# A change to a kernel

A Trainium2 kernel in raw Bass. Each change is traced through the code before it is run; then its result is given, and at the end why.

## The inputs

The reference program's inputs, by name, type and shape:

~~~text
x: float32 [2048, 64]
adj: int32 [2048, 2048]
L0_gnn_W: float32 [64, 64]
L0_gnn_a: float32 [128, 1]
L1_gnn_W: float32 [64, 64]
L1_gnn_a: float32 [128, 1]
L2_gnn_W: float32 [2, 64, 64]
L2_gnn_lin_w: float32 [2, 128, 32]
L2_gnn_lin_b: float32 [2, 32]
L2_gnn_attn: float32 [2, 32, 1]
L2_gnn_mlp_w: float32 [192, 64]
L2_gnn_mlp_b: float32 [64]
L3_gnn_w_k: float32 [64, 8]
L3_gnn_w_q: float32 [64, 8]
~~~

## The kernel

This version passes the check below. Parts that the changes do not touch are left out, as marked.

~~~python
import math
from contextlib import ExitStack
import concourse.bass as bass
from concourse import mybir
P = 128
N = 2048
F = 64
NB = N // P
CH = 1024
NCH = N // CH
CB = CH // P
HB = CB // 2
BANK = 512
U = 4
GAT = 4
# ... lines 16 to 24 left out
FIX = GAT
# ... lines 26 to 31 left out
CONST = {}
_at = 0
for _name, _width in (("ident", P), ("center", P), ("half", 2), ("lwT", 2 * P), ("atv", 2), ("lbv", 2),
                      ("av", GAT * 2), ("pick", 2), ("wt", GAT * 2 * (F + 2)), ("win", WIN), ("wTt", GAT * P)):
# ... lines 36 to 39 left out
LATE = {"mw": (0, 3 * P), "wkq": (3 * P, 4 * EMB), "mb": (3 * P + 4 * EMB, 1),
        "restore": (3 * P + 4 * EMB + 1, P)}
LATE_WIDTH = 4 * P + 4 * EMB + 1
def program(nc, xT_d, cst_d, late_d, adjT_d, out_d):
# ... lines 44 to 47 left out
    with ctx:
# ... lines 49 to 52 left out
        def sem(name):
            return ctx.enter_context(nc.semaphore(name))
# ... lines 55 to 67 left out
        def const(name):
            if name in LATE:
                at, width = LATE[name]
                return late[:, at:at + width]
            at, width = CONST[name]
            return cst[:, at:at + width]
        ident, center, pick = const("ident"), const("center"), const("pick")
        wt = const("wt").rearrange("p (l k) -> p l k", l=GAT)
        wt4 = const("wt").rearrange("p (l h f) -> p l h f", l=GAT, h=2)
        half = const("half")
# ... lines 78 to 80 left out
        wTt = const("wTt")[0:F].rearrange("p (l k) -> p l k", l=GAT)
        av = const("av")[0:F].rearrange("p (l t) -> p l t", l=GAT)
# ... lines 83 to 95 left out
        hq = sb("hq", [P, NCH, BANK])
# ... lines 97 to 107 left out
        sq = sb("sq", [P, NCH, BANK])
# ... lines 109 to 125 left out
        nvs = sb("nvs", [P, GAT])
        nvb = sb("nvb", [P, GAT])
# ... lines 128 to 131 left out
        ff = sb("ff", [P, NB])
# ... lines 133 to 143 left out
        sT = sq[:, 1, :]
        seed = sb("seed", [P, 2])
        cg = h0
        Y = [t[:] for t in Wh]
        recB = [hq[:, c, :] for c in range(NCH)]
        z = [sS[:], sq[:, 0, :]]
        X = [ps(f"X{k}", [P, CH]) for k in range(2)]
        PROD = [ps(f"PROD{k}", [P, BANK]) for k in range(2)]
        S = ps("S", [P, BANK])
        M = ps("M", [P, BANK])
        EA = [M, S]
        EB = PROD
# ... lines 156 to 172 left out
        d_psum = sem("d_psum")
        sq_ready = sem("sq_ready")
        g_ready = sem("g_ready")
        h_ready = sem("h_ready")
        var_psum = sem("var_psum")
# ... lines 178 to 214 left out
        rec_ready = sem("rec_ready")
        rec_psum = sem("rec_psum")
        om_ready = sem("om_ready")
        t_ready = sem("t_ready")
        rp_ready = sem("rp_ready")
        e_ready = sem("e_ready")
        mlp_psum = sem("mlp_psum")
        c2_psum = sem("c2_psum")
        cg_ready = sem("cg_ready")
        sq2_ready = sem("sq2_ready")
# ... lines 225 to 230 stand in the diff
        top_scores = sem("top_scores")
        top_read = sem("top_read")
        part_scores = sem("part_scores")
        part_read = sem("part_read")
        m3_ready = sem("m3_ready")
        mrow_psum = sem("mrow_psum")
        mrow_ready = sem("mrow_ready")
        s_ready = sem("s_ready")
        a_masked = sem("a_masked")
        a_ready = sem("a_ready")
# ... lines 241 to 252 left out
        PART = [M, S, PROD[1]]
# ... lines 254 to 260 left out
        def back(n):
            return PROD[0][:] if n == 0 else (X[0][:, BANK:CH], M[:])[n % 2]
# ... lines 263 to 277 left out
        def blocks(c, hh):
            return slice(CB * c + HB * hh, CB * c + HB * (hh + 1))
        def bank(c, hh):
            return (EA, EB)[hh][c]
        def shift_bank(l, q):
            if l == 0 and q >= 2:
                return (PROD[1], M)[q - 2][:]
            return X[q // 2][:, (q % 2) * BANK:(q % 2 + 1) * BANK]
        def row_bank(n, hh):
            if n < NCH:
                return bank(n % 2, hh)
            return (X[1][:, 0:BANK] if n % 2 == 0 else M, EB[n % 2])[hh]
        def slot(n):
            return stage[:, SLOT_OF[n], :] if SLOT_OF[n] < 8 else aB[:, CH:N].bitcast(i32)
        def uses(n):
            return sum(1 for m in range(n + 1) if SLOT_OF[m] == SLOT_OF[n])
        def by_dve(n):
            return n < NB and n % 3 == 0
        def copies_by_dve(n):
            return sum(1 for m in range(n + 1) if by_dve(m))
        def copies_by_act(n):
# ... lines 299 to 304 stand in the diff
            return slice(F * hh, F * (hh + 1))
        def cols(c):
            return slice(c * CH, (c + 1) * CH)
        def half_cols(c, hh):
            return slice(c * CH + hh * BANK, c * CH + (hh + 1) * BANK)
        @block.sync
        def _(sp):
            sp.dma_start(cst[:, 0:FIRST], cst_d[:, 0:FIRST]).then_inc(ld_c, 16)
            sp.dma_start(x[:], xT_d.rearrange("c p n -> p c n")).then_inc(ld_x, 16)
            for n in range(NCH * NB):
# ... lines 315 to 329 left out
        def _(pool):
# ... lines 331 to 341 left out
            def inverse_root(dst, src):
                n_root[0] += 1
                pool.wait_ge(var_ready, n_root[0])
                pool.tensor_tensor(dst, src, mhalf[:], ALU.pow).then_inc(r_ready, 1)
            def below_one(c):
                pool.tensor_scalar(xq[:, c, :], x[:, c, :], -1.0, None, ALU.add).then_inc(xq_ready, 1)
            def mix_terms(c):
                pool.wait_ge(h0_ready, c + 1)
                pool.tensor_scalar(xq[:, c, :], h0[:, c, :], SLOPE, -(1 - SLOPE), ALU.mult, ALU.add).then_inc(xq_ready, 1)
# ... lines 351 to 357 left out
                below_one(c)
            for lf in (1, 2):
                for c in range(NCH):
                    inverse_root(part_of(rr, c), part_of(var, c))
                    if lf == 1:
                        pool.wait_ge(x_new, c + 1)
                        below_one(c)
            for c in range(NCH):
                mix_terms(c)
            pool.wait_ge(reachsq_ready, 1)
# ... lines 368 to 380 stand in the diff
                act.activation(row3[:], EB[n % 2][:].bitcast(bf16)[0:PARTS, :], ACT.Copy).then_inc(wrow_ready, 1)
            def w_broadcast(n):
                c = n % 2
                act.wait_ge(wB_psum, n + 1)
                for hh in range(2):
                    act.activation(wB[:, half_cols(c, hh)], row_bank(n, hh)[:], ACT.Copy).then_inc(wB_ready, 1)
            def shift_rows(l, lo, hi):
                act.wait_ge(nv_param, 1 + l // 3)
                for q in range(lo, hi):
                    act.wait_ge(nv_psum, 4 * l + q + 1)
                    act.activation(aB[:, q * BANK:(q + 1) * BANK], shift_bank(l, q),
                                   ACT.Identity, bias=nvb[:, l:l + 1], scale=nvs[:, l:l + 1]).then_inc(nv_ready, 1)
# ... lines 393 to 402 left out
            def sum_copy(l, c):
                act.wait_ge(p_free, (NCH * l + c + 1) * NB // 2)
                act.activation(sS[:], S[:], ACT.Copy).then_inc(s_copied, 1)
                act.wait_ge(prod_done, NCH * l + c + 1)
                act.activation(pS, PROD[c][:], ACT.Copy).then_inc(p_copied, 1)
            def elu_exp(l, c):
# ... lines 409 to 414 left out
                elif n == 7:
                    act.wait_ge(mlp_psum, 1)
                if l < 2:
                    ins = act.activation(eo, om, ACT.Exp)
                else:
                    ins = act.activation(eo, om, ACT.Exp, bias=lnS[:, 0:1])
                ins.then_inc(e_ready, 1)
            def feature_squares():
                act.wait_ge(h0_ready, NCH)
                act.activation(g[:].rearrange("p c n -> p (c n)"), Wh[0][:].rearrange("p b f -> p (b f)"),
# ... lines 425 to 437 stand in the diff
                b, part = n % NB, cols(n // NB)
                act.wait_ge(adj_ready, n + 1)
                act.activation(adj[:, b, part], nadj[:, b, part], ACT.Identity, bias=1.0,
                               saturate=False).then_inc(adj8_act, 1)
            adjacency8(1)
            adjacency8(2)
            w_row(0)
            w_broadcast(0)
            adjacency8(4)
            adjacency8(5)
# ... lines 448 to 452 left out
            for l in range(GAT):
# ... lines 454 to 473 left out
                for k in range(NB):
# ... lines 475 to 481 left out
                    if k == 11 and l == 3:
                        square(2 * GAT - 2)
# ... lines 484 to 493 left out
            def max_rows(c):
                act.wait_ge(mrow_psum, c + 1)
                act.activation(KQ[KPAD:KROWS, c, 0, :], PROD[1][:].bitcast(bf16)[KPAD:KROWS, :], ACT.Copy).then_inc(mrow_ready, 1)
# ... lines 497 to 499 left out
            def totals_copy(c):
                act.wait_ge(q_psum, c + 1)
                if c:
                    act.wait_ge(rowsum_psum, c)
                act.activation(sT, PROD[c][:], ACT.Copy).then_inc(rowsum_ready, 1)
            def reciprocal_copy(c):
                act.wait_ge(rowrec_psum, c + 1)
                act.activation(recB[c], (M, X[0])[c][:, 0:BANK], ACT.Copy).then_inc(recB_ready, 1)
            def turned(n):
                act.wait_ge(zT_psum, n + 1)
                q, c = n // NCH, n % NCH
                new = Y[q % 2][:, CB * c:CB * (c + 1), :].rearrange("p (h b) f -> p b h f", h=2)
                act.activation(new, back(n).rearrange("p (b h f) -> p b h f", b=HB, h=2),
                               ACT.Copy).then_inc(y_ready, 1)
# ... lines 514 to 520 stand in the diff
                if k == LOW_AT + 2:
                    max_rows(1)
            for k in range(NB):
                attention(NB + k)
                if k == 2:
                    totals_copy(0)
                if k == 8:
                    reciprocal_copy(0)
                if k == 14:
                    turned(0)
            totals_copy(1)
# ... lines 532 to 535 left out
        def _(pe):
            pe.wait_ge(consts, N_C)
            pe.wait_ge(ld_c, 16)
            for l in range(2):
# ... lines 540 to 542 left out
                last = pe.matmul(X[0][:, 8 + l:9 + l], lbv[:, l:l + 1].broadcast_to([32, P]), atv[:, l:l + 1],
                                 start=True, stop=True)
            last.then_inc(pe_prep, 1)
            def repeat(bank_of, count):
                for _ in range(count):
                    pe.matmul(bank_of[:, 0:BANK], bigI[:], nadj[:, 0, 0:BANK], start=True, stop=True)
            def centre(n):
                out = EB[n % 2][:]
                if n < 2:
                    pe.matmul(out, center, x[:, n, :], start=True, stop=True).then_inc(d_psum, 1)
                elif n % 2 == 0:
                    pe.wait_ge(p_copied, n - 1)
                    pe.wait_ge(x_new, n - 1)
                    pe.matmul(out, center, x[:, 0, :], start=True, stop=True).then_inc(d_psum, 1)
                else:
                    pe.wait_ge(rp_ready, n - 1)
                    pe.matmul(out, center, rp, start=False, stop=False)
                    pe.wait_ge(e_ready, n - 1)
                    pe.matmul(out, center, eo, start=False, stop=True).then_inc(d_psum, 1)
            def centre_old(n):
# ... lines 563 to 576 stand in the diff
                if lf < 3:
                    pe.wait_ge(g_ready, n + 1)
                    pe.wait_ge(var_ready, n + 1)
                else:
                    pe.wait_ge(h_ready, c + 1)
                width = 2 * (F + 2)
                for bb in range(HB):
                    last = pe.matmul(bank(c, bb // 2)[:, (bb % 2) * width:(bb % 2 + 1) * width],
                                     src[:, c, bb * P:(bb + 1) * P], wt[:, lf, :], start=True, stop=True)
                last.then_inc(wh_psum, 1)
            def w_rows(n):
                c = n % 2
                pe.wait_ge(w3_ready, n + 1)
                for b in range(CB):
                    last = pe.transpose(EB[c][:].bitcast(bf16)[0:PARTS, b * P:(b + 1) * P], w3[:, CB * c + b, :], identb[:])
# ... lines 592 to 598 left out
            def root_broadcast(c):
                pe.wait_ge(wB_ready, 2 * (4 + c + 1))
                for b in range(CB):
                    hh, bb = b // HB, b % HB
                    col = rr[:, CB * c + b:CB * c + b + 1].broadcast_to([P, F])
                    last = pe.matmul(EB[c][feat(hh), bb * P:(bb + 1) * P], col, ident, start=True, stop=True)
                last.then_inc(rb_psum, 1)
            def reach_row():
                pe.wait_ge(vext_ready, 1)
                pe.wait_ge(p_copied, 5)
                pe.transpose(PROD[0][0:2, 0:P], vext[:], ident).then_inc(vrow_psum, 1)
            def reach_spread():
                pe.wait_ge(diag_ready, 1)
                pe.matmul(PROD[0][:, 0:2], onef2[:], diag2[:], start=True, stop=True).then_inc(range_psum, 1)
            def early_levels(l, lo, hi):
                pe.wait_ge(level_ready, 2 * l)
                pe.wait_ge(wh_ready, 2 * (2 * l + 1))
                for jb in range(lo, hi):
                    for q in range(4):
                        pe.matmul(M[WIN * q:WIN * (q + 1), :], level[:, jb, :],
                                  adj[:, jb, q * BANK:(q + 1) * BANK], start=jb == 0, stop=False)
            def top_levels(l):
                pe.wait_ge(level_ready, 2 * l + 1)
                pe.wait_ge(wB_ready, 2 * (2 * l + 1))
                for jb in range(CB if l else 0, NB):
                    if l == 0:
                        chunk_levels(0, jb)
                        continue
                    for q in range(4):
                        last = pe.matmul(M[WIN * q:WIN * (q + 1), :], level[:, jb, :],
                                         adj[:, jb, q * BANK:(q + 1) * BANK], start=jb == 0, stop=jb == NB - 1)
# ... lines 630 to 633 left out
                elif l:
                    repeat(X[0], 4)
                else:
                    for hh in range(2):
                        repeat(X[1][:, hh * BANK:(hh + 1) * BANK], 1)
                shift_products(l, 0, 4 if l else 2)
            def chunk_levels(c, jb):
                if by_dve(NB * c + jb):
                    pe.wait_ge(adj8_dve, copies_by_dve(NB * c + jb))
                else:
                    pe.wait_ge(adj8_act, copies_by_act(NB * c + jb))
                for q in range(2 * c, 2 * c + 2):
                    last = pe.matmul(M[WIN * q:WIN * (q + 1), :], level[:, jb, :],
                                     adj[:, jb, q * BANK:(q + 1) * BANK], start=jb == 0, stop=jb == NB - 1)
                if jb == NB - 1:
                    last.then_inc(top_psum, 1)
            def shift_products(l, lo, hi):
# ... lines 651 to 653 left out
                for q in range(lo, hi):
                    rows = slice(WIN * q, WIN * (q + 1))
# ... lines 656 to 664 left out
            def products(l, c, k):
                t = NB * (NCH * l + c) + k
                pe.wait_ge(p_ready, t + 1)
                for hh in range(2):
                    last = pe.matmul(PROD[c][feat(hh), :], Wh[l % 2][:, k, :], prob[:, t % U, hh * BANK:(hh + 1) * BANK],
# ... lines 670 to 674 left out
            def sums(l, c, k):
# ... lines 676 to 683 left out
                for strip in range(4):
                    tile, hh = t - 1 + strip // 2, strip % 2
                    src = acc[c] if tile == t - 1 and k - 1 in added(c_all) else prob[:, tile % U, :]
                    last = pe.matmul(S[32 * strip:32 * strip + 32, :], onesf[:, 0:32],
                                     src[:, hh * BANK:(hh + 1) * BANK], start=k == first_sum(c_all),
                                     stop=k == NB - 1)
                last.then_inc(p_free, 1)
            def total(l, c):
                pe.wait_ge(s_copied, NCH * l + c + 1)
                for bb in range(HB):
                    last = pe.matmul(EA[c][:, 2 * bb:2 * bb + 2], sS[:, bb * P:(bb + 1) * P], pick, start=True, stop=True)
                last.then_inc(sum_psum, 1)
            def reciprocal_rows(l, c):
                pe.wait_ge(rec_ready, NCH * l + c + 1)
                for bb in range(HB):
                    for hh in range(2):
                        col = rec8[:, 2 * bb + hh:2 * bb + hh + 1].broadcast_to([P, F])
                        last = pe.matmul(EA[c][feat(hh), bb * P:(bb + 1) * P], col, ident, start=True, stop=True)
                last.then_inc(rec_psum, 1)
            def mlp(c):
                n = NCH * 3 + c
                pe.wait_ge(ld_late, 16)
                pe.wait_ge(p_copied, n + 1)
                for k, src in enumerate((h0, h1)):
                    pe.matmul(EB[c][:], mw[:, k, :], src[:, c, :], start=k == 0, stop=False)
                pe.wait_ge(t_ready, n + 1)
                pe.matmul(EB[c][:], mw[:, 2, :], tb, start=False, stop=False)
                pe.wait_ge(e_ready, n + 1)
                pe.matmul(EB[c][:], mw[:, 2, :], eo, start=False, stop=True).then_inc(mlp_psum, 1)
            def centre_mlp(c):
                pe.wait_ge(x_new, 2 * 2 + c + 1)
# ... lines 715 to 726 stand in the diff
                last.then_inc(kq_psum, 1)
            def first_turn(c):
                for bb in range(HB):
                    last = pe.transpose(M[:, bb * P:(bb + 1) * P], cg[:, c, bb * P:(bb + 1) * P], ident)
                last.then_inc(y0_psum, 1)
            def key_rows(c):
                pe.wait_ge(kst_ready, c + 1)
                for t, st in ((1, Qst), (0, Kst)):
                    for b in range(CB):
                        last = pe.transpose(bank(c, t)[:].bitcast(bf16)[0:KROWS, b * P:(b + 1) * P], st[:, b, :], identb[:])
# ... lines 737 to 743 left out
            for l in range(GAT):
# ... lines 745 to 750 left out
            pe.matmul(X[1][:, 0:FIX], onesf[0:F, 0:1].broadcast_to([F, P]), wsq[:], start=True,
# ... lines 752 to 757 left out
            for l in range(GAT):
# ... lines 759 to 761 left out
                repeat(M, 17 if l else 8)
# ... lines 763 to 768 left out
                for c in range(NCH):
                    for p in range(NB // 2):
# ... lines 771 to 780 left out
                        if l == 0 and c == 0:
# ... lines 782 to 789 left out
                            for jb in range(4 + k if p else 2, 6 + k if p < 6 else 0):
                                chunk_levels(1, jb)
# ... lines 792 to 826 left out
                        else:
# ... lines 828 to 831 left out
                            if p == 5:
                                variances(6)
                                centre_again(0)
                            if p == 6:
                                keys(0)
                if l == 3:
                    repeat(X[0], 2)
# ... lines 839 to 841 left out
                if l < 2:
# ... lines 843 to 850 left out
                    repeat(X[0], 2)
                if l == 2:
# ... lines 853 to 856 left out
                    repeat(X[0], 4)
            def key_block(c, t, b, side=slice(0, P)):
                return slice(0, KPAD), c, t, slice(b * P + side.start, b * P + side.stop)
            def top_score(s):
                cs, b = s // CB, s % CB
                if s >= 2:
                    pe.wait_ge(top_read, s - 1)
                for hh in range(2):
                    last = pe.matmul(X[s % 2][:, hh * BANK:(hh + 1) * BANK], KQ[key_block(0, 0, b)],
                                     KQ[0:KPAD, cs, 1, hh * BANK:(hh + 1) * BANK], start=True, stop=True)
                last.then_inc(top_scores, 1)
            def part_score(h):
                b, q = h // 4, h % 4
                if h >= 3:
                    pe.wait_ge(part_read, h - 2)
                for side in range(2):
                    last = pe.matmul(PART[h % 3][feat(side), :], KQ[key_block(1, 0, b, feat(side))],
                                     KQ[0:KPAD, q // 2, 1, (q % 2) * BANK:(q % 2 + 1) * BANK], start=True, stop=True)
                last.then_inc(part_scores, 1)
            def max_rows(c):
                pe.wait_ge(m3_ready, c + 1)
# ... lines 878 to 896 stand in the diff
                                         KQ[0:KROWS, jb // CB, 1, (jb % CB) * P + F * side:(jb % CB) * P + F * (side + 1)],
                                         KQ[0:KROWS, c, 0, hh * BANK:(hh + 1) * BANK], start=not by_product(s), stop=True,
                                         skip_group_check=True)
                last.then_inc(s_ready, 1)
            def propagate(out, c, src, jb):
                for hh in range(2):
                    last = pe.matmul(out[feat(hh), :], src[:, jb, :], kept(c, jb)[:, hh * BANK:(hh + 1) * BANK],
                                     start=jb == 0, stop=jb == NB - 1)
                return last
            def absorb(s):
# ... lines 907 to 909 left out
                last = propagate(PROD[s // NB], s // NB, Y[1], s % NB)
                if s % NB == NB - 1:
                    last.then_inc(q_psum, 1)
            def row_totals(c):
                pe.wait_ge(rowsum_ready, c + 1)
                for bb in range(HB):
                    last = pe.matmul((M, X[0])[c][:, 2 * bb:2 * bb + 2], sT[:, bb * P:(bb + 1) * P],
                                     ident[:, F - 1::F], start=True, stop=True)
                last.then_inc(rowsum_psum, 1)
            def spread_totals(c):
                pe.wait_ge(rowrec_ready, c + 1)
                for b in range(CB):
                    hh, bb = b % 2, b // 2
                    col = rec8[:, b:b + 1].broadcast_to([P, F])
                    last = pe.matmul((M, X[0])[c][feat(hh), bb * P:(bb + 1) * P], col, ident, start=True, stop=True)
                last.then_inc(rowrec_psum, 1)
            def turn(n):
# ... lines 927 to 929 left out
                for bb in range(HB):
                    rows = z[n % 2][:, bb * P:(bb + 1) * P]
                    if n < NCH:
                        last = pe.matmul(back(n)[:, bb * P:(bb + 1) * P], rows, restore, start=True, stop=True)
                    else:
                        last = pe.transpose(back(n)[:, bb * P:(bb + 1) * P], rows, ident)
                last.then_inc(zT_psum, 1)
                if n < NCH:
                    if n:
                        pe.wait_ge(x_restored, n)
                    pe.matmul(S[:], restore, z[n], start=True, stop=True).then_inc(restored_psum, 1)
            key_rows(0)
            mlp(1)
            pe.wait_ge(kT_ready, 2)
# ... lines 944 to 969 stand in the diff
                if s + 2 < 2 * NB:
                    score(s + 2)
                for h in range(EARLY + A_ROUND * s, min(EARLY + A_ROUND * (s + 1), 4 * CB)):
                    part_score(h)
                if s == LOW_AT + 1:
                    max_rows(1)
                if s:
                    absorb(s - 1)
                if s == NB + 4:
                    row_totals(0)
# ... lines 980 to 984 left out
            for q in range(1, 4):
                for c in range(NCH):
                    n = NCH * q + c
                    for jb in range(NB):
                        if c == 0 and jb == 0:
# ... lines 990 to 992 left out
                        if c == 0 and jb == CB:
                            pe.wait_ge(y_ready, n)
                        if c == 1 and jb == 0:
                            pe.wait_ge(z_ready, n - 2)
                        last = propagate(PROD[c] if q % 2 == 0 else X[1][:, c * BANK:(c + 1) * BANK], c, Y[(q + 1) % 2], jb)
                        if q == 1 and c == 0:
                            if jb == 1:
                                row_totals(1)
                            if jb == 3:
                                spread_totals(1)
                        if jb == (6 if q == 1 else 3) and n - 1 < 3 * NCH and (c == 0):
                            turn(n - 1)
                        if jb == 4 and c == 1 and q < 3:
# ... lines 1006 to 1008 left out
        def _(dve):
            steps = [0]
            def link(ins):
                steps[0] += 1
                ins.then_inc(dve_step, 1)
                dve.wait_ge(dve_step, steps[0])
            def signal(ins, s, value):
                ins.then_inc(s, 1)
                dve.wait_ge(s, value)
            def bcast(t, n):
                return t.unsqueeze(2).broadcast_to([P, t.shape[1], n])
            def split(src, dst):
                link(dve.tensor_copy(dst[0], src))
                link(dve.tensor_tensor(r1[:], src, dst[0], ALU.subtract))
                link(dve.tensor_copy(dst[1], r1[:]))
# ... lines 1024 to 1030 stand in the diff
                dve.wait_ge(var_psum, n + 1)
                dve.tensor_scalar(var[:, CB * c:CB * (c + 1)].rearrange("p (h b) -> p h b", h=2),
                                  sums_of(n)[:, 300:300 + CB].rearrange("p (b h) -> p h b", h=2), 1.0 / F, 1e-5,
                                  ALU.mult, ALU.add).then_inc(var_ready, 1)
            def quarter(t, c, i):
                return t[:, CB * c:CB * (c + 1)].rearrange("p (h i b) -> p h i b", h=2, i=2)[:, :, i, :]
            def feature_block(n, i):
                return bank(n % 2, i)[:, 0:4 * (F + 2)].rearrange("p (b h f) -> p h b f", b=2, h=2)
            def features(n):
                lf, c = n // 2, n % 2
# ... lines 1041 to 1044 left out
                for i in range(2):
                    raw = feature_block(n, i)[:, :, :, F:F + 2]
                    if lf < 3:
                        scale = quarter(rr, c, i).unsqueeze(3).broadcast_to([P, 2, 2, 2])
                        link(dve.tensor_tensor(dst[:, :, i, :, :], raw, scale, ALU.mult))
                    else:
                        link(dve.tensor_copy(dst[:, :, i, :, :], raw))
            def feature_rows(n, i):
# ... lines 1053 to 1055 left out
                if lf < 3:
                    scale = quarter(rr, c, i).unsqueeze(3).broadcast_to([P, 2, 2, F])
                    ins = dve.tensor_tensor(dst, raw, scale, ALU.mult)
                else:
                    ins = dve.tensor_copy(dst, raw)
                ins.then_inc(wh_ready, 1)
            def row_parts(n):
                lf, c = n // 2, n % 2
                u = uv[lf % 2][:, CB * c:CB * (c + 1), 0]
                if lf < 2:
                    link(dve.tensor_scalar(wS[:], u, -(1 - SLOPE), None, ALU.mult))
                else:
                    link(dve.tensor_scalar(wS[:], u, cb[:, lf - 2:lf - 1], -(1 - SLOPE), ALU.add, ALU.mult))
                signal(split(wS[:], [w3[:, CB * c:CB * (c + 1), k] for k in range(PARTS)]), w3_ready, n + 1)
            def value_levels(l):
# ... lines 1071 to 1073 left out
                dve.tensor_scalar(v8[par][:], v, 1 - SLOPE, None, ALU.mult)
                dve.tensor_scalar(v2[par][:], v, SLOPE, None, ALU.mult)
            def block_levels(l, lo, hi):
                v = uv[l % 2][:, lo:hi, 1]
                link(dve.scalar_tensor_tensor(gridz[:, lo:hi, :], v.unsqueeze(2).broadcast_to([P, hi - lo, WIN]),
                                              istep[:, l:l + 1], win.unsqueeze(1).broadcast_to([P, hi - lo, WIN]),
                                              ALU.mult, ALU.add))
# ... lines 1081 to 1087 left out
            def reach_diagonal():
                dve.wait_ge(vrow_psum, 1)
                link(dve.tensor_reduce(rowx[:], PROD[0][0:2, 0:P], AX.X, ALU.max))
                dve.tensor_scalar(diag2[:], ident[0:2, 0:2], rowx[:], None, ALU.mult).then_inc(diag_ready, 1)
            def reach_square():
                dve.wait_ge(range_psum, 1)
                dve.tensor_scalar(rng[:, 0:1], PROD[0][:, 0:1], 1e-30, None, ALU.max).then_inc(reachsq_ready, 1)
            def reach_bound():
                dve.wait_ge(reach_ready, 1)
                link(dve.tensor_tensor(reach[:], reach[:], rng[:, 0:1], ALU.mult))
                link(dve.tensor_scalar(reach[:], reach[:], (1 - SLOPE) * 1.001 / REACH, SLOPE, ALU.mult, ALU.add))
                link(dve.tensor_scalar(bound[:, 3:4], bound[:, 3:4], reach[:], None, ALU.mult))
                link(dve.tensor_scalar(step[:, 3:4], bound[:, 3:4], 2.0 / SPAN, None, ALU.mult))
                link(dve.reciprocal(istep[:, 3:4], step[:, 3:4]))
                dve.tensor_scalar(nvs[:, 3:4], step[:, 3:4], -1.0, None, ALU.mult)
                signal(dve.scalar_tensor_tensor(nvb[:, 3:4], step[:, 3:4], float(LOW * WIN + LEAN), bound[:, 3:4],
                                                ALU.mult, ALU.add), nv_param, 2)
            def weight_squares():
                dve.wait_ge(prep_ready, 3)
                dst = wt4[0:F, 0:FIX, 0, F + 1:F + 2].rearrange("p l t -> p (l t)")
                dve.tensor_tensor(wsq[:], dst, dst, ALU.mult).then_inc(wsq_ready, 1)
# ... lines 1109 to 1111 left out
            def value_bounds():
                dve.wait_ge(norm_ready, 1)
                link(dve.tensor_tensor(bound[:], norm[:], normsq[:], ALU.mult))
                link(dve.tensor_scalar(bound[:], bound[:], REACH, None, ALU.mult))
                link(dve.tensor_scalar(step[:], bound[:], 2.0 / SPAN, None, ALU.mult))
                link(dve.reciprocal(istep[:], step[:]))
                dve.tensor_scalar(nvs[:, 0:FIX], step[:], -1.0, None, ALU.mult)
                signal(dve.scalar_tensor_tensor(nvb[:, 0:FIX], step[:], float(LOW * WIN + LEAN), bound[:], ALU.mult,
                                                ALU.add), nv_param, 1)
            def top_codes(n, rows):
                dve.wait_ge(top_psum, n)
                dve.tensor_scalar(code[rows, :], M[rows, :].bitcast(i32), float(LOW * 2 ** 16), float(TOP * 2 ** 16), ALU.max,
                                  ALU.min).then_inc(code_ready, 1)
            def low_rows(l, c, hh):
                return sq[:, hh, :] if l == 0 and c == 0 else tbuf[:, hh * BANK:(hh + 1) * BANK]
            def target_first(l, c, hh):
# ... lines 1128 to 1130 left out
                link(dve.scalar_tensor_tensor(low_rows(l, c, hh), aB[:, b], SLOPE, wB[:, b], ALU.mult, ALU.subtract))
# ... lines 1132 to 1142 left out
            def accumulate(l, c, k):
# ... lines 1144 to 1146 left out
                if k == 1:
                    ins = dve.tensor_tensor(acc[c], prob[:, (t - 1) % U, :], prob[:, t % U, :], ALU.add)
                else:
                    dve.wait_ge(p_added, added_by(c_all, k) - 1)
                    ins = dve.tensor_tensor(acc[c], acc[c], prob[:, t % U, :], ALU.add)
                ins.then_inc(p_added, 1)
            def reciprocals(l, c):
                n = NCH * l + c
                dve.wait_ge(sum_psum, n + 1)
                dve.reciprocal(rec8[:], EA[c][:, 0:CB]).then_inc(rec_ready, 1)
            def falling(l, c):
# ... lines 1158 to 1160 left out
                dve.scalar_tensor_tensor(om, pS, 0.0, EA[c][:], ALU.min, ALU.mult).then_inc(om_ready, 1)
            def rising(l, c):
                dve.wait_ge(rec_psum, NCH * l + c + 1)
                dve.wait_ge(p_copied, NCH * l + c + 1)
                signal(dve.scalar_tensor_tensor(rp, pS, 0.0, EA[c][:], ALU.max, ALU.mult), rp_ready, NCH * l + c + 1)
            def shifted(l, c):
# ... lines 1167 to 1169 left out
                signal(dve.scalar_tensor_tensor(tb, rp, s, xq[:, c, :], ALU.mult, ALU.add), t_ready, n + 1)
            def activated(l, c):
                n = NCH * l + c
                dve.wait_ge(e_ready, n + 1)
                ins = dve.tensor_tensor((x, x, h1)[l][:, c, :], tb, eo, ALU.add)
                if l < 2:
                    signal(ins, x_new, n + 1)
                else:
                    signal(ins, h_ready, n - 3)
            def input_rows(c):
                dve.wait_ge(rb_psum, c + 1)
                signal(dve.tensor_tensor(h0[:, c, :], g[:, c, :], EB[c][:], ALU.mult), h0_ready, c + 1)
            def mlp_rows(c):
                dve.wait_ge(ld_late, 16)
                dve.wait_ge(mlp_psum, c + 1)
                ins = dve.scalar_tensor_tensor(x[:, c, :], EB[c][:], mb, x[:, c, :], ALU.add, ALU.add)
                signal(ins, x_new, 2 * 2 + c + 1)
            def norms(c):
                dve.wait_ge(kq_psum, c + 1)
                dve.wait_ge(r_ready, 7 + 2 * c)
                b = slice(CB * c, CB * (c + 1))
                link(dve.tensor_tensor(var[:, b].rearrange("p (h b) -> p h b", h=2),
                                       EB[c][:, 0:CB].rearrange("p (b h) -> p h b", h=2),
                                       rr[:, b].rearrange("p (h b) -> p h b", h=2), ALU.mult))
                link(dve.tensor_tensor(var[:, b], var[:, b], rr[:, b], ALU.mult))
                dve.tensor_scalar(var[:, b], var[:, b], 1e-24, None, ALU.max).then_inc(var_ready, 1)
            def keys_scaled(c):
                dve.wait_ge(r_ready, 8 + 2 * c)
                b = slice(CB * c, CB * (c + 1))
                link(dve.tensor_tensor(ff[:, b], ff[:, b], rr[:, b], ALU.mult))
                link(dve.tensor_scalar(ffk[:, b], ff[:, b], 1.0 / math.sqrt(EMB), None, ALU.mult))
                raw = EB[c][:, 16:16 + HB * 4 * EMB].rearrange("p (b h e) -> p h b e", b=HB, h=2)
                new = kq[:].rearrange("p (h b) t e -> p h b t e", h=2)
                def spread(t):
                    return t[:, b].rearrange("p (h b) -> p h b", h=2).unsqueeze(3).broadcast_to([P, 2, HB, EMB])
                dve.tensor_tensor(new[:, :, :, 0, :], raw[:, :, :, 0:EMB], spread(ffk), ALU.mult)
                link(dve.tensor_tensor(new[:, :, :, 1, :], raw[:, :, :, EMB:], spread(ff), ALU.mult))
            def keys_split(c):
                dve.wait_ge(keys_clear, 3)
                link(dve.tensor_copy(parts[:, :, :, 0, :], kq[:]))
                link(dve.tensor_tensor(kqr[:], kq[:], parts[:, :, :, 0, :], ALU.subtract))
                link(dve.tensor_copy(parts[:, :, :, 1, :], kqr[:]))
                link(dve.tensor_tensor(kqr[:], kqr[:], parts[:, :, :, 1, :], ALU.subtract))
                link(dve.tensor_copy(parts[:, :, :, 2, :], kqr[:]))
                if c:
                    dve.wait_ge(kT_psum, c)
                Ks = Kst[:, :, 0:KR].rearrange("p n (a r) -> p n a r", a=PARTS)
                Qs = Qst[:, :, 0:KR].rearrange("p n (a b e) -> p n a b e", a=PARTS, b=PARTS)
                for t in range(PARTS):
# ... lines 1219 to 1232 stand in the diff
            dve.tensor_scalar(bigI[:], ident, BIG, None, ALU.mult).then_inc(dve_const, 1)
            dve.wait_ge(pe_prep, 1)
            dve.tensor_copy(cb[:], X[0][:, 8:10])
            dve.tensor_copy(av[:, 2:4, :], X[0][0:F, 0:4].rearrange("p (l t) -> p l t", l=2)).then_inc(prep_ready, 1)
            def mask_words(n):
                dve.wait_ge(ld_adj[SLOT_OF[n]], 16 * uses(n))
                dve.tensor_scalar(nadj[:, n % NB, cols(n // NB)], slot(n), 0, -1.0, ALU.is_gt, ALU.add).then_inc(adj_ready, 1)
            def convert(n):
                dve.wait_ge(ld_adj[SLOT_OF[n]], 16 * uses(n))
                if n < NB - 1:
# ... lines 1243 to 1254 left out
            for hh in range(2):
                dve.tensor_copy(wt4[feat(hh), :, hh, F:F + 2],
                                X[0][feat(hh), 16:16 + 2 * GAT].rearrange("p (l t) -> p l t", l=GAT)).then_inc(prep_ready, 1)
# ... lines 1258 to 1270 left out
            for l in range(GAT):
# ... lines 1272 to 1283 left out
                top_codes(l + 2 if l else 1, slice(0, P if l else P // 2))
# ... lines 1285 to 1296 left out
                for k in range(NB):
                    exponents(l, 0, k)
                    if l == 0:
# ... lines 1300 to 1302 left out
                        if k == 13:
                            top_codes(2, slice(P // 2, P))
# ... lines 1305 to 1376 left out
            def top_maxima(s):
                cs, b = s // CB, s % CB
                dve.wait_ge(top_scores, s + 1)
                dve.tensor_reduce(tops[:, b, cs:cs + 1], X[s % 2][:], AX.X, ALU.max).then_inc(top_read, 1)
# ... lines 1381 to 1392 left out
            def masked(s):
                dve.wait_ge(a_ready, s + 1)
                dve.scalar_tensor_tensor(kept(0, s), nadj[:, s, cols(0)], 1.0, kept(0, s), ALU.add,
                                         ALU.mult).then_inc(a_masked, 1)
            def row_reciprocals(c):
# ... lines 1398 to 1400 left out
                dve.reciprocal(rec8[:], (M, X[0])[c][:, 0:CB]).then_inc(rowrec_ready, 1)
            def scaled(n):
# ... lines 1403 to 1409 left out
                src = PROD[c][:] if q % 2 == 0 else X[1][:, c * BANK:(c + 1) * BANK]
                ins = dve.tensor_tensor(z[n % 2], src, recB[c], ALU.mult)
                signal(ins, z_ready, n + 1)
                if q % 2:
                    coef = (0.5, 1.0 / 6.0)[q // 2]
                    ins = dve.scalar_tensor_tensor(x[:, c, :], z[n % 2], coef, x[:, c, :], ALU.mult, ALU.add)
                    if q == 3:
                        ins.then_inc(out_ready, 1)
                    else:
                        link(ins)
            def restored(c):
                dve.wait_ge(restored_psum, c + 1)
                signal(dve.tensor_tensor(x[:, c, :], x[:, c, :], S[:], ALU.add), x_restored, c + 1)
# ... lines 1423 to 1439 stand in the diff
            for h in range(4 * CB):
                part_maxima(h)
            max_parts(1)
            for s in range(NB):
                if not by_product(s):
                    masked(s)
            row_reciprocals(0)
            scaled(0)
            restored(0)
            row_reciprocals(1)
# ... lines 1450 to 1453 left out
def kernel(**inputs):
# ... lines 1455 to 1461 left out
    def put(name, value, rows=slice(None)):
        to, table = (late, LATE) if name in LATE else (cst, CONST)
        at, width = table[name]
        to[rows, at:at + width] = value
    put("ident", np.eye(P))
    put("center", np.kron(np.eye(2), np.eye(F) - 1.0 / F))
# ... lines 1468 to 1471 left out
    for hh in range(2):
        rows = slice(F * hh, F * (hh + 1))
        wide = np.zeros((F, GAT, 2, F + 2), dtype=np.float32)
# ... lines 1475 to 1482 left out
        put("half", np.arange(2) == hh, rows)
        put("mb", a["L2_gnn_mlp_b"].reshape(F, 1), rows)
    restore = np.eye(P)
    for hh in range(2):
# ... lines 1487 to 1491 left out
    put("wTt", np.concatenate([wT, wT], axis=2).reshape(F, -1), slice(0, F))
    av = np.zeros((F, GAT, 2), dtype=np.float32)
    for l, name in enumerate(("L0_gnn_a", "L1_gnn_a")):
        av[:, l, :] = a[name].reshape(2, F).T
    put("av", av.reshape(F, -1), slice(0, F))
    put("lwT", a["L2_gnn_lin_w"].transpose(2, 0, 1).reshape(32, -1), slice(0, 32))
    put("atv", a["L2_gnn_attn"][:, :, 0].T, slice(0, 32))
    put("lbv", a["L2_gnn_lin_b"].T, slice(0, 32))
# ... lines 1500 to 1514 left out
~~~

## The check

Each version is built for the chip and then run in the instruction-level simulator with its race detector on. The run must end, and the outputs must be finite and agree with the reference within bounds. A version can fail by a data race, a semaphore race, a deadlock, NaN or inf, wrong values, a read of memory that it has not written, or a refusal by the build. The simulator fills memory that was never written with NaN and refuses most reads of bytes that still belong to an earlier tile.

## Change 1, to the kernel above

~~~diff
--- before.py
+++ after.py
@@ -225,6 +225,7 @@
         kq_psum = sem("kq_psum")
         y0_psum = sem("y0_psum")
         y0_ready = sem("y0_ready")
+        y0_ones = sem("y0_ones")
         kst_ready = sem("kst_ready")
         kT_psum = sem("kT_psum")
         kT_ready = sem("kT_ready")
@@ -299,6 +300,8 @@
             return sum(1 for m in range(n + 1) if not by_dve(m))
         def centred(n):
             return EA[n % 2] if n >= 6 else EB[n % 2]
+        def again(c):
+            return (M, PROD[0])[c]
         def sums_of(n):
             return EB[n % 2] if n >= 6 else EA[n % 2]
         def feat(hh):
@@ -368,13 +371,19 @@
             pool.tensor_tensor(reach[:], rng[:, 0:1], mhalf[:, 0:1], ALU.pow).then_inc(reach_ready, 1)
             for c in range(NCH):
                 inverse_root(part_of(rr, c), part_of(var, c))
+                if c:
+                    pool.wait_ge(y0_psum, 1)
+                    pool.memset(Y[1][:, :, F - 1:F], 1.0).then_inc(y0_ones, 1)
                 inverse_root(part_of(ff, c), part_of(var, c))
         @block.scalar
         def _(act):
             act.wait_ge(consts, N_C)
             act.activation(seed[:, 0:1], lnS[:], ACT.Square)
             def square(n):
-                act.wait_ge(d_psum, n + 1)
+                if n == 2 * GAT - 1:
+                    act.wait_ge(g_ready, n + 1)
+                else:
+                    act.wait_ge(d_psum, n + 1)
                 act.activation(sq[:, n % 2, :], centred(n)[:], ACT.Square).then_inc(sq_ready, 1)
             def w_row(n):
                 act.wait_ge(wrow_psum, n + 1)
@@ -425,13 +434,22 @@
                                ACT.Square).then_inc(wsquare_ready, 1)
             def centred_copy(c):
                 act.wait_ge(c2_psum, c + 1)
-                act.activation(cg[:, c, :], EA[c][:], ACT.Copy).then_inc(cg_ready, 1)
-                act.activation(sq[:, c, :], EA[c][:], ACT.Square).then_inc(sq2_ready, 1)
+                act.activation(cg[:, c, :], again(c)[:], ACT.Copy).then_inc(cg_ready, 1)
+                act.activation((sq, hq)[c][:, c, :], again(c)[:], ACT.Square).then_inc(sq2_ready, 1)
             def kq_rows(c):
                 act.wait_ge(kT_psum, c + 1)
                 for t in (1, 0):
                     act.activation(KQ[0:KROWS, c, t, :], bank(c, t)[:].bitcast(bf16)[0:KROWS, :],
                                    ACT.Copy).then_inc(kT_ready, 1)
+            def first_rows(c):
+                act.wait_ge(kst_ready, c + 1)
+                act.wait_ge(y0_psum, c + 1)
+                for bb in range(HB):
+                    for hh in range(2):
+                        b = CB * c + HB * hh + bb
+                        ins = act.activation(Y[1][:, b, 0:F - 1], M[:, (2 * bb + hh) * F:(2 * bb + hh) * F + F - 1],
+                                             ACT.Identity, scale=ff[:, b:b + 1])
+                ins.then_inc(y0_ready, 1)
             for n in range(NCH):
                 square(n)
             def adjacency8(n):
@@ -514,7 +532,9 @@
             kq_rows(0)
             square(2 * GAT - 1)
             centred_copy(1)
+            first_rows(0)
             kq_rows(1)
+            first_rows(1)
             max_rows(0)
             for k in range(NB):
                 attention(k)
@@ -563,14 +583,14 @@
                 pe.wait_ge(p_copied, n - 1)
                 pe.wait_ge(xq_ready, n - 1)
                 pe.matmul(EB[n % 2][:], center, xq[:, n % 2, :], start=True, stop=False)
-            def column_sums(out, c, at):
+            def column_sums(out, src, at):
                 for bb in range(HB):
-                    last = pe.matmul(out[:, at + 2 * bb:at + 2 * bb + 2], sq[:, c, bb * P:(bb + 1) * P], half,
+                    last = pe.matmul(out[:, at + 2 * bb:at + 2 * bb + 2], src[:, bb * P:(bb + 1) * P], half,
                                      start=True, stop=True)
                 return last
             def variances(n):
                 pe.wait_ge(sq_ready, n + 1)
-                column_sums(sums_of(n), n % 2, 300).then_inc(var_psum, 1)
+                column_sums(sums_of(n), sq[:, n % 2, :], 300).then_inc(var_psum, 1)
             def features(n):
                 lf, c = n // 2, n % 2
                 src = g if lf < 3 else h1
@@ -715,12 +735,12 @@
                 pe.matmul(EA[c][:], center, x[:, c, :], start=True, stop=True).then_inc(d_psum, 1)
             def centre_again(c):
                 pe.wait_ge(g_ready, 6 + c + 1)
-                pe.matmul(EA[c][:], center, g[:, c, :], start=True, stop=True).then_inc(c2_psum, 1)
+                pe.matmul(again(c)[:], center, g[:, c, :], start=True, stop=True).then_inc(c2_psum, 1)
             def keys(c):
                 pe.wait_ge(var_ready, 7 + 2 * c)
                 pe.wait_ge(cg_ready, c + 1)
                 pe.wait_ge(sq2_ready, c + 1)
-                column_sums(EB[c], c, 0)
+                column_sums(EB[c], (sq, hq)[c][:, c, :], 0)
                 for bb in range(HB):
                     last = pe.matmul(EB[c][:, 16 + bb * 4 * EMB:16 + (bb + 1) * 4 * EMB],
                                      cg[:, c, bb * P:(bb + 1) * P], wkq, start=True, stop=True)
@@ -878,19 +898,23 @@
                 for b in range(CB):
                     last = pe.transpose(PROD[1][:].bitcast(bf16)[KPAD:KROWS, b * P:(b + 1) * P], w3[:, CB * c + b, :], identb[:])
                 last.then_inc(mrow_psum, 1)
-            def score(s):
+            def score_masks(s):
                 c, jb = s // NB, s % NB
-                if s % NB == 0:
-                    pe.wait_ge(mrow_ready, c + 1)
-                if s == 0:
+                if s < 2:
                     pe.wait_ge(top_read, NB)
-                if s >= 2:
+                else:
                     pe.wait_ge(a_ready, s - 1)
                 if by_product(s):
                     for hh in range(2):
                         for side in range(2):
                             pe.matmul(X[s % 2][feat(side), hh * BANK:(hh + 1) * BANK], bigI[:, feat(side)],
                                       nadj[:, jb, half_cols(c, hh)], start=True, stop=False, skip_group_check=True)
+            def score(s):
+                c, jb = s // NB, s % NB
+                if s > 1:
+                    score_masks(s)
+                if jb == 0:
+                    pe.wait_ge(mrow_ready, c + 1)
                 for hh in range(2):
                     for side in range(2):
                         last = pe.matmul(X[s % 2][feat(side), hh * BANK:(hh + 1) * BANK],
@@ -944,26 +968,37 @@
             top_score(0)
             centre_mlp(1)
             top_score(1)
+            centre_again(1)
             variances(7)
             top_score(2)
-            centre_again(1)
             first_turn(0)
             top_score(3)
             keys(1)
-            for b in range(4, 7):
-                top_score(b)
+            top_score(4)
+            repeat(PROD[0], 2)
+            top_score(5)
+            repeat(PROD[0], 3)
+            top_score(6)
+            repeat(PROD[0], 4)
+            top_score(7)
+            repeat(PROD[0], 3)
             key_rows(1)
-            top_score(7)
-            pe.wait_ge(y0_ready, 2)
+            pe.wait_ge(y0_ones, 1)
+            pe.wait_ge(y0_ready, 1)
             first_turn(1)
+            repeat(PROD[0], 3)
             pe.wait_ge(kT_ready, 3)
             for b in range(CB, NB):
                 top_score(b)
+                repeat(PROD[0], 2)
             pe.wait_ge(kT_ready, 4)
-            pe.wait_ge(y0_ready, 4)
+            pe.wait_ge(y0_ready, 2)
             part_score(0)
             part_score(1)
+            score_masks(0)
             max_rows(0)
+            score_masks(1)
+            repeat(PROD[0], 2)
             score(0)
             score(1)
             for s in range(2 * NB):
@@ -1024,7 +1059,10 @@
                 link(dve.tensor_tensor(r2[:], r1[:], dst[1], ALU.subtract))
                 return dve.tensor_copy(dst[2], r2[:])
             def clip(n):
-                dve.wait_ge(sq_ready, n + 1)
+                if n == 2 * GAT - 1:
+                    dve.wait_ge(d_psum, n + 1)
+                else:
+                    dve.wait_ge(sq_ready, n + 1)
                 signal(dve.tensor_scalar(g[:, n % 2, :], centred(n)[:], 0.0, None, ALU.max), g_ready, n + 1)
             def variance(n):
                 c = n % 2
@@ -1219,14 +1257,6 @@
                     dve.tensor_copy(Ks[:, :, t, :], parts[:, :, 0, :, :].rearrange("p n a e -> p n (a e)"))
                     ins = dve.tensor_copy(Qs[:, :, :, t, :], parts[:, :, 1, :, :])
                 signal(ins, kst_ready, c + 1)
-            def first_rows(c):
-                dve.wait_ge(y0_psum, c + 1)
-                b = slice(CB * c, CB * (c + 1))
-                new = Y[1][:, b, 0:F - 1].rearrange("p (h b) f -> p b h f", h=2)
-                old = M[:].rearrange("p (b h f) -> p b h f", b=HB, h=2)[:, :, :, 0:F - 1]
-                scale = ff[:, b].rearrange("p (h b) -> p b h", h=2).unsqueeze(3).broadcast_to([P, HB, 2, F - 1])
-                dve.memset(Y[1][:, b, F - 1:F], 1.0).then_inc(y0_ready, 1)
-                dve.tensor_tensor(new, old, scale, ALU.mult).then_inc(y0_ready, 1)
             dve.wait_ge(consts, N_C)
             dve.wait_ge(ld_c, 16)
             dve.tensor_copy(identb[:], ident).then_inc(dve_const, 1)
@@ -1423,17 +1453,17 @@
             mlp_rows(1)
             top_maxima(0)
             clip(7)
+            top_maxima(1)
             variance(7)
-            for b in range(1, 4):
+            for b in range(2, 4):
                 top_maxima(b)
             norms(1)
-            first_rows(0)
-            top_maxima(4)
+            for b in range(4, 6):
+                top_maxima(b)
             keys_scaled(1)
             keys_split(1)
-            for b in range(5, CB):
+            for b in range(6, CB):
                 top_maxima(b)
-            first_rows(1)
             for b in range(CB, NB):
                 top_maxima(b)
             max_parts(0)
~~~

### Trace

1. The diff in order.
- New semaphore `y0_ones`.
- `again(c)` = M for c=0 and PROD[0] for c=1.
- Pool: at c=1, wait `y0_psum` 1, then memset column F-1 of Y[1].
- ACT: `square(7)` waits `g_ready` 8.
- `centred_copy` reads `again(c)`; its squares go to sq[:,0] for c=0 and hq[:,1] for c=1.
- `first_rows` moves from DVE to ACT, with one `y0_ready` increment per chunk. It is called around `kq_rows(1)`.
- PE: `column_sums` takes a source; `centre_again` writes `again(c)`; `score` is split, with `score_masks(0)` and `score_masks(1)` moved earlier; the tail is reordered, with `repeat(PROD[0], ..)`.
- DVE: `clip(7)` waits `d_psum` 8; `first_rows` is removed; the `top_maxima` calls move.

2. Swap of clip and square at n=7. Both read `centred(7)` = EA[1] = S. `d_psum` counts centres 0..5, then `centre_mlp(0)`=7 and `centre_mlp(1)`=8. DVE clips after 8 and signals `g_ready` 8; ACT squares after `g_ready` 8. So the two reads of S never overlap. The next S writer is `key_rows(1)` (t=0, bank(1,0)=S), behind `variances(7)`, which waits `sq_ready` 8. No bank collision.

3. Does `centre_again(1)` overwrite live data in PROD[0]? Its earlier contents are the `keys(0)` output, read by DVE `norms(0)` and `keys_scaled(0)`, and the `key_rows(0)` output (bank(0,1) = EB[0] = PROD[0]), read by ACT `kq_rows(0)`. `key_rows(0)` waits `kst_ready` 1, which follows the first pair of reads. PE then executes `pe.wait_ge(kT_ready, 2)`, which covers both ACT reads, before `top_score(0)` and everything after it. The bank is free.

4. Squares for c=1. `centre_again(1)` now precedes `variances(7)`, so ACT could square the second centring before PE has read sq[:,1]. The destination is `(sq, hq)[c][:, c, :]` = hq[:,1], and `keys(1)` reads that same slice after `sq2_ready` 2. sq[:,1] keeps the first squares for `variances(7)`. hq and sq are declared alike, [P, NCH, BANK].
The printed later use of hq[:,1] is recB[1], written by `reciprocal_copy(1)` in the attention phase, well after `keys(1)`. Names made on omitted lines might share hq. If eo or om did, `elu_exp(3, 1)` and `mlp(1)` finished with them before `mlp_psum` 2, which precedes `x_new`, `g_ready` 8 and `c2_psum` 2. Other aliases are not visible.

5. PROD[1] in `keys(1)`: `variances(7)` puts sums at columns 300..307, and DVE reads them. `keys(1)` waits `var_ready` 7+2=9. The increments are variance 0..6 = 7, norms(0) = 8, variance(7) = 9. Correct.

6. The `repeat(PROD[0], ..)` calls start after `keys(1)`, which has waited `cg_ready` 2 and `sq2_ready` 2, so ACT has finished reading PROD[0]. PART is M, S, PROD[1], so no part score lives there. `absorb(0)` restarts PROD[0] with start=jb==0, discarding the filler.

7. `first_rows` values. DVE used source (bb, h, f) and destination block h*HB+bb. ACT reads M at (2*bb+hh)*64, 63 columns, and writes block CB*c+4*hh+bb with scale ff[:, b]. For c=0, bb=0, hh=1: columns 64..126 to block 4. For c=1, bb=3, hh=1: columns 448..510 to block 15. The mapping matches. A [P,1] scale is a legal ACTIVATE operand, and ScalarE may read PSUM and write SBUF.
Is ff final? `keys_scaled(c)` writes ff before `keys_split(c)` signals `kst_ready` c+1, and ACT waits for that. While ACT reads ff[:,0:8], Pool and DVE write ff[:,8:16], which is disjoint.

8. Only the last of the eight ACTIVATEs increments `y0_ready`. The Trainium skill's PSUM page gives the ScalarE queue as strict FIFO, and increments attached to an engine instruction fire on its completion. Issue order alone would not prove completion of the other seven, but a strict FIFO on one datapath supports it. These are independent writes, with no same-engine read after write.

9. M lifetime. `first_turn(0)` writes M after `kT_ready` 2. `first_turn(1)` waits `y0_ready` 1, so chunk 0 is copied out. `part_score(0)` writes M after `y0_ready` 2. The old targets 2 and 4 become 1 and 2, matching one increment per chunk.

10. Ones column. Pool writes Y[1][:, :, 63:64] for all 16 blocks. Former readers of Wh[1] are PE products of layer 3; `y0_psum` 1 comes from a later PE instruction, and PE matmuls complete in order. ACT writes only 0:63, so the bytes are disjoint. PE waits `y0_ones` 1 before any absorb. The column is written once and covered.

11. Circular wait? PE: top 0, centre_mlp(1), top 1, centre_again(1) [g 8], variances(7) [sq 8], top 2 [top_read 1], first_turn(0), top 3 [2], keys(1), top 4 [3], top 5 [4], top 6 [5], top 7 [6], key_rows(1).
DVE: max 0, clip 7, max 1, variance 7, max 2, 3, norms(1), max 4, 5, keys_scaled(1), keys_split(1), max 6, 7.
Top 3 needs max 1, which needs top 1 only. Max 4 follows norms(1), which needs `kq_psum` 2 and `r_ready` 9; Pool gives 9 after `var_ready` 9, before its new wait. Top 6 then proceeds, and top 7 needs max 5, which needs top 5. `r_ready` 10 sits behind Pool's `y0_psum` 1, already posted before `keys(1)`. `key_rows(1)` needs `kst_ready` 2, reached without max 6. ACT: square 7, centred_copy(1), first_rows(0) [y0_psum 1, kst 1], kq_rows(1) [kT_psum 2], first_rows(1). Each producer comes earlier; no cycle.

12. `score_masks(0)` and `score_masks(1)` wait `top_read` 16, so both X tensors are fully read. DVE reaches all sixteen maxima before `max_parts(0)`. The `start=True` mask stays open while `max_rows`, the other X's masks and `repeat` run, but these target PROD[1], other X banks and PROD[0], so no has_written bit of the pending group is cleared. `score(0)` then adds with start = not by_product and does not mask again, since `if s > 1`. At s=16 masks come before the `mrow_ready` 2 wait, still behind `a_ready` 15. For s=2 the wait is `a_ready` 1, as before.

13. Waits removed with DVE `first_rows`: `y0_psum` 1 and 2. DVE's next M reads are part maxima, whose data comes from later PE part scores. `keys_split(1)` keeps its own `kT_psum` 1 wait. Nothing printed relied on the removed waits.

14. Weighing: no certain fault appears, and no possible one on the printed lines. The riskiest new access is `centre_again(1)` into PROD[0], closed by `pe.wait_ge(kT_ready, 2)`; next is hq[:,1], closed for printed uses by the `sq2_ready` wait in `keys(1)`. Remaining doubt is in unseen aliases. The forecast is that the version passes.

Verdict before the run: it passes the check (chance of passing: 86 in 100).

### Result

The version passed the check. It also gave the right result on a Trainium2 chip.

## Why change 1 passed

A near version failed with a data race:

~~~text
RaceCondition: Single-core race (core 0)
WRITE(sq) without proper synchronization with prior op READ(sq) which is PE instruction #1635, but this WRITE is only synchronized with PE instructions through #1634.
Prior Instruction I-2999 :  PE Matmult wait:S[sq_ready]>=8 out=[dt.float32@PROD1_set+300:[[512, 128], [1, 2]]] in=[dt.float32@cst_set+256:[[1600, 128], [1, 2]], dt.float32@sq_set+512:[[1024, 128], [1, 128]]] start_tensor_calc=True stop_tensor_calc=True tile_size=(128, 128) tile_position=(0, 0) 
[cut]
~~~

From that version to this one:

~~~diff
--- before.py
+++ after.py
@@ -436,5 +436,5 @@
                 act.wait_ge(c2_psum, c + 1)
                 act.activation(cg[:, c, :], again(c)[:], ACT.Copy).then_inc(cg_ready, 1)
-                act.activation(sq[:, c, :], again(c)[:], ACT.Square).then_inc(sq2_ready, 1)
+                act.activation((sq, hq)[c][:, c, :], again(c)[:], ACT.Square).then_inc(sq2_ready, 1)
             def kq_rows(c):
                 act.wait_ge(kT_psum, c + 1)
@@ -584,12 +584,12 @@
                 pe.wait_ge(xq_ready, n - 1)
                 pe.matmul(EB[n % 2][:], center, xq[:, n % 2, :], start=True, stop=False)
-            def column_sums(out, c, at):
+            def column_sums(out, src, at):
                 for bb in range(HB):
-                    last = pe.matmul(out[:, at + 2 * bb:at + 2 * bb + 2], sq[:, c, bb * P:(bb + 1) * P], half,
+                    last = pe.matmul(out[:, at + 2 * bb:at + 2 * bb + 2], src[:, bb * P:(bb + 1) * P], half,
                                      start=True, stop=True)
                 return last
             def variances(n):
                 pe.wait_ge(sq_ready, n + 1)
-                column_sums(sums_of(n), n % 2, 300).then_inc(var_psum, 1)
+                column_sums(sums_of(n), sq[:, n % 2, :], 300).then_inc(var_psum, 1)
             def features(n):
                 lf, c = n // 2, n % 2
@@ -741,5 +741,5 @@
                 pe.wait_ge(cg_ready, c + 1)
                 pe.wait_ge(sq2_ready, c + 1)
-                column_sums(EB[c], c, 0)
+                column_sums(EB[c], (sq, hq)[c][:, c, :], 0)
                 for bb in range(HB):
                     last = pe.matmul(EB[c][:, 16 + bb * 4 * EMB:16 + (bb + 1) * 4 * EMB],
~~~

The tightest place is the second centring of chunk 1. PE now issues `centre_again(1)` before `variances(7)`. ACT runs `centred_copy(1)` after `act.wait_ge(c2_psum, c + 1)`, and value 2 proves PE's work finished only through `centre_again(1)`. It says nothing about the later `column_sums(sums_of(n), sq[:, n % 2, :], 300)`, which reads `sq[:, 1, :]`.

The near version squared into that same slice. Its message names the pair's read: a PE Matmult waiting `sq_ready` >= 8, input `sq_set+512`, output `PROD1_set+300`, which is the first matmul of `variances(7)`, #1635. The write was ordered only through #1634, likely `centre_again(1)`. The write is likely the `ACT.Square` of `centred_copy(1)`.

Here `act.activation((sq, hq)[c][:, c, :], again(c)[:], ACT.Square)` sends chunk 1 to `hq[:, 1, :]`. `keys(1)` reads the same slice through `(sq, hq)[c][:, c, :]` after `pe.wait_ge(sq2_ready, c + 1)`. The first squares stay intact for `variances(7)`.

The rule comes from the message and the code: a semaphore orders only work up to its increment, so a read issued after it is unprotected. Whether the near version goes wrong on a chip was not run.

The trace in hindsight. The forecast was right. Step 4 decided it: it saw that ACT could square before PE had read `sq[:,1]`, and closed that with the move to `hq[:,1]`. Recounts agree: `var_ready` 9 before `keys(1)`, `kT_ready` 2 after `kq_rows(0)`, `y0_ready` 2 after both chunks, block 15 from columns 448..510. Step 4 left open whether names on left-out lines share `hq`; the pass shows no race there in the simulator. Step 12 relied on `by_product`, whose definition is not printed, though masks and scores use the same call. The pass also settles the wait order of step 11 for this build.

To carry over. When a producer is moved ahead of another instruction on its queue, check every write released by the producer's semaphore against what the overtaken instruction still reads; that semaphore does not cover it.
